# A change to a kernel

A Trainium2 kernel in raw Bass. Each change is traced through the code before it is run; then its result is given, and at the end why.

## The inputs

From the reference program:

~~~python
kernel_name = 'mk_seq_preln_d1_jaxref_r4_9e2440'
~~~

The reference program's inputs, by name, type and shape:

~~~text
L0_attn_x: float32 [2, 1024, 512]
L0_attn_wq: float32 [512, 512]
L0_attn_wk: float32 [512, 128]
L0_attn_wv: float32 [512, 128]
L0_attn_wo: float32 [512, 512]
L0_ffn_gate_W_packed: int32 [4096, 256]
L0_ffn_gate_scales: float32 [4096, 16]
L0_ffn_up_W_packed: int32 [4096, 256]
L0_ffn_up_scales: float32 [4096, 16]
L0_ffn_down_W_packed: int32 [512, 2048]
L0_ffn_down_scales: float32 [512, 128]
~~~

## The kernel

This version passes the check below. Parts that the changes do not touch are left out, as marked.

~~~python
from contextlib import ExitStack
import concourse.bass as bass
import numpy as np
from concourse import mybir
F32 = mybir.dt.float32
F32R = mybir.dt.float32r
BF16 = mybir.dt.bfloat16
FP8 = mybir.dt.float8e5
I32 = mybir.dt.int32
U32 = mybir.dt.uint32
ALU = mybir.AluOpType
ACT = mybir.ActivationFunctionType
AX_X = mybir.AxisListType.X
P = 128
B, T, D = 2, 1024, 512
HEADS, KV_HEADS, HD = 16, 4, 32
REP = HEADS // KV_HEADS
KV = KV_HEADS * HD
MLP, QBLOCK = 4096, 32
TILES = B * T // P
QT_TILES = T // P
DC = D // P
BANK = 512
EPS = 1e-5
MASKED = -1e30
GELU_C, GELU_A = 0.7978845608028654, 0.044715
GROUP = 2 * P
GROUPS = MLP // GROUP
CHUNKS = B * T // BANK
WORDS = D // 2 * GROUP // P
CODE_SCALE = float(2 ** 14)
class Slots:
    def __init__(self, count, period, first, lag):
        self.count, self.period, self.first, self.lag = count, period, first, lag
    def run(self, eng, emit):
        loops = (self.count - self.first) // self.period
        for j in range(self.first):
            emit(0, j)
        with eng.Fori(0, loops) as k:
            for j in range(self.first, self.first + self.period):
                emit(k, j)
        for j in range(self.first, self.count + self.lag - loops * self.period):
            emit(loops, j)
    def live(self, k, j):
        return not isinstance(k, int) or 0 <= self.period * k + j < self.count
def wait(eng, sem, value):
    if not isinstance(value, int) or value > 0:
        eng.wait_ge(sem, value)
def block_kernel(nc, x_in, wq_in, wk_in, wv_in, wo_in, rope_in, codes_in, scales_in, out):
    with ExitStack() as ctx:
        def sem(name):
            return ctx.enter_context(nc.semaphore(name))
        def in_scope(scope):
            return lambda name, cols, dt=F32: scope.enter_context(nc.sbuf_tensor(name, [P, cols], dt))
        sb = in_scope(ctx)
        x_res = sb("x_res", TILES * D)
        ident = sb("ident", P)
        ident_bf = sb("ident_bf", P, BF16)
        causal = sb("causal", P, BF16)
        stats = sb("stats", 2 * 6)
# ... lines 61 to 67 left out
        neg_max = sb("neg_max", 4)
        row_sum = sb("row_sum", 2 * REP)
        inv_sum = sb("inv_sum", REP)
        with ExitStack() as scope_c:
            sb = in_scope(scope_c)
            q_nat = sb("q_nat", KV_HEADS * TILES * P)
# ... lines 74 to 76 left out
            with ExitStack() as scope_ab:
                sb = in_scope(scope_ab)
                v_nat = sb("v_nat", KV_HEADS * TILES * HD)
                k_stack = sb("k_stack", KV_HEADS * TILES * P, F32R)
                with ExitStack() as scope_a:
                    sb = in_scope(scope_a)
                    W = D + 2 * KV
# ... lines 84 to 94 left out
                probs = [sb(f"probs{r}", T) for r in range(4)]
                probs_t = [sb(f"probs_t{r}", BANK) for r in range(4)]
                q_parts = [sb(f"q_parts{r}", REP * 4 * HD, F32R) for r in range(2)]
                q_stack = [sb(f"q_stack{r}", REP * P, F32R) for r in range(2)]
# ... lines 99 to 110 left out
        sb = in_scope(ctx)
# ... lines 112 to 116 left out
        psum = ctx.enter_context(nc.psum_tensor("psum", [P, 8 * BANK], F32))
        def bank(n, cols=BANK, at=0):
            return psum[:, n * BANK + at:n * BANK + at + cols]
        x_in_dma = [sem("x_in_dma0"), sem("x_in_dma1")]
        w_dma, rope_dma, wo_dma = sem("w_dma"), sem("rope_dma"), sem("wo_dma")
        consts = sem("consts")
# ... lines 123 to 126 left out
        a_qkv_ps, a_qkv_sb, a_rope, a_rotated, a_k_hi, a_k_parts, a_kt_ps, a_kt_sb = (sem("a_" + n) for n in (
            "qkv_ps", "qkv_sb", "rope", "rotated", "k_hi", "k_parts", "kt_ps", "kt_sb"))
        b_q_hi, b_q_parts, b_qt_ps, b_qt_sb = sem("b_q_hi"), sem("b_q_parts"), sem("b_qt_ps"), sem("b_qt_sb")
        b_scores, b_max, b_exp, b_pt_ps, b_pt_act, b_pt_dve, b_pv, b_inv, b_out = (sem("b_" + n) for n in (
            "scores", "max", "exp", "pt_ps", "pt_act", "pt_dve", "pv", "inv", "out"))
# ... lines 132 to 142 left out
        def wait_apart(eng, sem, value):
            wait(eng, sem, value)
            if not isinstance(value, int):
                eng.sem_inc(passed[eng.engine])
        def f32(ap):
            return ap.bitcast(F32)
        def by_g(ap, cols):
            return ap.rearrange("p (g c) -> p g c", g=KV_HEADS, c=cols)
        A = Slots(TILES, period=4, first=6, lag=4)
        def x_tile(t):
            return x_res[:, bass.ds(t * D, D)]
        PAIR_STEPS = QT_TILES * REP
        BS = Slots(KV_HEADS * B * PAIR_STEPS, period=PAIR_STEPS, first=8, lag=4)
        def step(k, j):
            s = j % PAIR_STEPS
            return k + j // PAIR_STEPS, s // REP, s % REP, PAIR_STEPS * k + j
        def n_parts(i):
            return -(-(i + 1) // 4)
        PAIR_PARTS = REP * sum(n_parts(i) for i in range(QT_TILES))
        def part(k, j, c=0):
            s = j % PAIR_STEPS
            before = sum(n_parts(r // REP) for r in range(s)) + c
            return PAIR_PARTS * (k + j // PAIR_STEPS) + before, before
        def evacuated(eng, k, j, c, ago):
            n, r = part(k, j, c)
            half = PAIR_PARTS // 2 * (k + j // PAIR_STEPS) + (r - ago) // 2 + 1
            wait(eng, b_pt_dve if (r - ago) % 2 else b_pt_act, half)
        C = Slots(TILES, period=2, first=6, lag=4)
        GROUP_ITEMS = CHUNKS * 2
        DS = Slots(GROUPS * GROUP_ITEMS, period=2 * GROUP_ITEMS, first=GROUP_ITEMS, lag=2)
        PIECE_AT = {2: 0, 4: 1, 6: 2}
        def piece(k, j):
            if j % GROUP_ITEMS in PIECE_AT and DS.live(k, j + GROUP_ITEMS):
                m = PIECE_AT[j % GROUP_ITEMS]
                g = j // GROUP_ITEMS + 1
                return m, g % 2, 6 * k + 3 * g + m
            return None
        def columns(buf, m):
            return buf[:, m * 2 * WORDS:(m + 1) * 2 * WORDS]
        block = ctx.enter_context(nc.Block())
        @block.sync
        def _(sp):
            for u in range(TILES // 2):
                wait(sp, x_in_dma[u % 2], 16 * (u // 2))
                sp.dma_start(x_res[:, u * 2 * D:(u + 1) * 2 * D].rearrange("p (n d) -> p n d", n=2),
                             x_in[u * 2 * P:(u + 1) * 2 * P, :].rearrange("(n p) d -> p n d", p=P)
                             ).then_inc(x_in_dma[u % 2], 16)
            sp.wait_ge(a_kt_sb, TILES)
            sp.wait_ge(a_k_parts, TILES)
            sp.dma_start(wo_raw[:].rearrange("p (c n) -> p c n", c=DC),
                         wo_in.rearrange("(c p) n -> p c n", p=P)).then_inc(wo_dma, 16)
            sp.wait_ge(b_out, KV_HEADS * TILES)
            sp.wait_ge(wo_lo_done, 1)
            def load_group(g):
                sp.dma_start(codes[:], codes_in[bass.ds(g, 1), :, :].rearrange("g p w -> (g p) w")
                             ).then_inc(codes_dma, 16)
                sp.dma_start(scales[:], scales_in[bass.ds(g, 1), :, :].rearrange("g s w -> (g s) w").unsqueeze(1)
                             .broadcast_to([P // 16, 16, 3 * WORDS])).then_inc(scales_dma, 16)
            load_group(0)
            with sp.Fori(1, GROUPS) as g:
                sp.wait_ge(d_w, g * 3)
                load_group(g)
            for j in range(CHUNKS):
                sp.wait_ge(d_acc, 4 * ((GROUPS - 1) * CHUNKS + j + 1))
                sp.dma_start(out[j * BANK:(j + 1) * BANK, :].rearrange("(n p) d -> p n d", p=P),
                             x_res[:, j * 4 * D:(j + 1) * 4 * D].rearrange("p (n d) -> p n d", n=4)
                             ).then_inc(out_dma, 16)
            sp.wait_ge(out_dma, 16 * CHUNKS)
        @block.gpsimd
        def _(pool):
            passed[pool.engine] = waits_of_pool
            pool.memset(minus_half[:], -0.5).then_inc(consts, 1)
            pool.memset(ident[:], 0.0).then_inc(consts, 1)
            pool.memset(ident_bf[:], 0.0).then_inc(consts, 1)
            pool.memset(causal[:], 0.0).then_inc(consts, 1)
            pool.wait_ge(consts, 4)
            for m in (ident, ident_bf):
                pool.affine_select(out=m[:], in_=m[:], compare_op=ALU.not_equal, fill=1.0, base=0,
                                   pattern=[[-1, P]], channel_multiplier=1).then_inc(consts, 1)
            pool.affine_select(out=causal[:], in_=causal[:], compare_op=ALU.is_ge, fill=MASKED, base=0,
                               pattern=[[-1, P]], channel_multiplier=1).then_inc(consts, 1)
            def inverse_deviation(t, r, mean_sem, veps_sem, rstd_sem):
                wait_apart(pool, mean_sem, t + 1)
                pool.tensor_scalar(var_eps[:, r:r + 1], mean_var[:, 2 * r + 1:2 * r + 2], EPS, None,
                                   ALU.add).then_inc(veps_sem, 1)
                pool.wait_ge(veps_sem, t + 1)
                pool.tensor_tensor(rstd[:, r:r + 1], var_eps[:, r:r + 1], minus_half[:],
                                   ALU.pow).then_inc(rstd_sem, 1)
            def slot_a(k, j):
# ... lines 232 to 234 left out
                if A.live(k, j - 3):
                    t, r = t - 3, (j - 3) % 2
                    wait_apart(pool, a_rope, t + 1)
                    wait_apart(pool, a_k_hi, t - 1)
# ... lines 239 to 251 left out
                    parts = k_parts[r][:].rearrange("p (g s d) -> p g s d", g=KV_HEADS, s=4)
                    twice = k_nat[r][:].rearrange("p (g d) -> p g d", d=HD).unsqueeze(2).broadcast_to(
                        [P, KV_HEADS, 2, HD])
                    pool.tensor_copy(parts[:, :, 0:2, :], twice).then_inc(a_k_hi, 1)
                    pool.wait_ge(a_k_hi, t + 1)
                    pool.tensor_tensor(parts[:, :, 2:4, :], twice, f32(parts[:, :, 0:2, :]),
                                       ALU.subtract).then_inc(a_k_parts, 1)
            A.run(pool, slot_a)
            pool.wait_ge(a_kt_sb, TILES)
            units = Slots(KV_HEADS * TILES, period=2, first=2, lag=0)
            def unit(k, j):
                u, r = 2 * k + j, j % 2
                wait_apart(pool, b_qt_ps, u - 1)
                parts = q_parts[r][:].rearrange("p (h a s d) -> p h a s d", h=REP, a=2, s=2)
                twice = q_nat[:, bass.ds(u * P, P)].rearrange("p (h d) -> p h d", h=REP).unsqueeze(2).broadcast_to(
                    [P, REP, 2, HD])
                pool.tensor_copy(parts[:, :, :, 0, :], twice).then_inc(b_q_hi, 1)
                wait_apart(pool, b_q_hi, u + 1)
                pool.tensor_tensor(parts[:, :, :, 1, :], twice, f32(parts[:, :, :, 0, :]),
                                   ALU.subtract).then_inc(b_q_parts, 1)
            units.run(pool, unit)
            pool.wait_ge(b_out, KV_HEADS * TILES)
            def weights_low(m, buf, n):
                pool.wait_ge(d_w_hi, n + 1)
                pool.tensor_tensor(columns(wg_lo[buf], m), w_full[:], f32(columns(wg_hi[buf], m)),
                                   ALU.subtract).then_inc(d_w_lo, 1)
# ... lines 278 to 289 left out
            def slot_d(k, j):
                s = DS.period * k + j
                if p := piece(k, j):
                    weights_low(*p)
                if DS.live(k, j):
                    pool.wait_ge(d_y_hi, s + 1)
                    pool.tensor_tensor(act_lo[j % 4][:], y_buf[j % 2][:], f32(act_hi[j % 4][:]),
                                       ALU.subtract).then_inc(d_y_lo, 1)
            DS.run(pool, slot_d)
        @block.scalar
        def _(act):
# ... lines 301 to 328 left out
            act.wait_ge(wo_dma, 16)
            act.activation(wo_hi[:], wo_raw[:], ACT.Copy).then_inc(wo_hi_done, 1)
            def queries_out(r, u):
                act.wait_ge(b_qt_ps, u + 1)
                wait(act, b_scores, REP * (u - 1))
                act.activation(q_stack[r][:], bank(7), ACT.Copy).then_inc(b_qt_sb, 1)
            queries_out(0, 0)
            def slot_b(k, j):
                if BS.live(k, j):
                    _, i, h, s = step(k, j)
                    keys = (i + 1) * P
                    u = QT_TILES * k + j // REP
                    act.wait_ge(b_max, s + 1)
                    if not isinstance(k, int) or s >= 4:
                        wait(act, b_pt_ps, part(k, j - 3)[0])
                    if h == 0:
                        wait(act, b_out, u - 1)
                    act.activation(probs[j % 4][:, 0:keys], psum[:, j % 2 * 2 * BANK:j % 2 * 2 * BANK + keys], ACT.Exp,
                                   bias=neg_max[:, j % 4:j % 4 + 1],
                                   accum_out=row_sum[:, (i % 2) * REP + h:(i % 2) * REP + h + 1]).then_inc(b_exp, 1)
                if BS.live(k, j - 2):
                    _, i, h, s = step(k, j - 2)
                    for c in range(n_parts(i)):
                        n, r = part(k, j - 2, c)
                        if r % 2 == 0:
                            cols = min(i + 1 - 4 * c, 4) * P
                            act.wait_ge(b_pt_ps, n + 1)
                            wait(act, b_pv, n - 3)
                            act.activation(probs_t[r % 4][:, 0:cols], bank(4, cols), ACT.Copy).then_inc(b_pt_act, 1)
                if j % REP == 1 and BS.live(k, j + 3):
                    queries_out((j + 3) // REP % 2, QT_TILES * k + (j + 3) // REP)
            BS.run(act, slot_b)
            def weights_high(m, buf, n):
                act.wait_ge(d_w, n + 1)
                act.activation(columns(wg_hi[buf], m), w_full[:], ACT.Copy).then_inc(d_w_hi, 1)
# ... lines 364 to 396 left out
        def _(dve):
            passed[dve.engine] = waits_of_dve
            def moments(t, r, r4, stats_sem, mean_sem):
                st = stats[:, 6 * r:6 * r + 6]
                dve.bn_stats(st, x_tile(t)).then_inc(stats_sem, 1)
                wait_apart(dve, stats_sem, t + 1)
                dve.bn_aggr(mean_var[:, 2 * r4:2 * r4 + 2], st).then_inc(mean_sem, 1)
            def normalise(t, r, r4, xn_sem):
                dve.tensor_scalar(xn[r][:], x_tile(t), mean_var[:, 2 * r4:2 * r4 + 1], rstd[:, r4:r4 + 1],
                                  ALU.subtract, ALU.mult).then_inc(xn_sem, 1)
# ... lines 407 to 436 left out
            dve.wait_ge(wo_hi_done, 1)
            dve.tensor_tensor(wo_lo[:], wo_raw[:], f32(wo_hi[:]), ALU.subtract).then_inc(wo_lo_done, 1)
            def slot_b(k, j):
                if BS.live(k, j):
                    _, i, h, s = step(k, j)
                    dve.wait_ge(b_scores, s + 1)
                    dve.tensor_reduce(neg_max[:, j % 4:j % 4 + 1],
                                      psum[:, j % 2 * 2 * BANK:j % 2 * 2 * BANK + (i + 1) * P],
                                      axis=AX_X, op=ALU.max, negate=True).then_inc(b_max, 1)
                if BS.live(k, j - 2):
                    _, i, h, s = step(k, j - 2)
                    for c in range(n_parts(i)):
                        n, r = part(k, j - 2, c)
                        if r % 2 == 1:
                            cols = min(i + 1 - 4 * c, 4) * P
                            dve.wait_ge(b_pt_ps, n + 1)
                            wait(dve, b_pv, n - 3)
                            dve.tensor_copy(probs_t[r % 4][:, 0:cols], bank(5, cols)).then_inc(b_pt_dve, 1)
                if j % REP == 3 and BS.live(k, j - 4):
                    _, i, h, s = step(k, j - 4)
                    u = QT_TILES * k + (j - 4) // REP
                    dve.wait_ge(b_pv, part(k, j - 3)[0])
                    dve.reciprocal(inv_sum[:], row_sum[:, (i % 2) * REP:(i % 2 + 1) * REP]).then_inc(b_inv, 1)
                    dve.wait_ge(b_inv, u + 1)
                    dve.tensor_tensor(q_nat[:, bass.ds(u * P, P)].rearrange("p (h d) -> p h d", d=HD),
                                      bank(6, P).rearrange("p (h d) -> p h d", d=HD),
                                      inv_sum[:].unsqueeze(2).broadcast_to([P, REP, HD]), ALU.mult
                                      ).then_inc(b_out, 1)
            BS.run(dve, slot_b)
            def unpack(m, n, group_count):
                if m == 0:
                    dve.wait_ge(codes_dma, group_count)
                    dve.wait_ge(scales_dma, group_count)
                words = codes[:, m * WORDS:(m + 1) * WORDS].bitcast(U32)
                dve.tensor_scalar(bits_a[:], words, 12, 0xF0000, ALU.logical_shift_left,
                                  ALU.bitwise_and).then_inc(d_bits, 1)
                dve.wait_ge(d_bits, 4 * n + 1)
                dve.scalar_tensor_tensor(bits_b[:], words, 0xF, bits_a[:], ALU.bitwise_and,
                                         ALU.bitwise_or).then_inc(d_bits, 1)
                dve.wait_ge(d_bits, 4 * n + 2)
                dve.scalar_tensor_tensor(bits_a[:], bits_b[:], 3, bits_b[:], ALU.logical_shift_left,
                                         ALU.bitwise_or).then_inc(d_bits, 1)
                dve.wait_ge(d_bits, 4 * n + 3)
                dve.tensor_scalar(bits_b[:], bits_a[:], 1, 0x008E008E, ALU.logical_shift_left,
                                  ALU.bitwise_and).then_inc(d_bits, 1)
                wait_apart(dve, d_bits, 4 * n + 4)
                wait_apart(dve, d_w_lo, n)
                value = bits_b[:].bitcast(FP8).rearrange("p (w b) -> p b w", b=4)
                for nibble in range(2):
                    last = dve.scalar_tensor_tensor(w_full[:, nibble * WORDS:(nibble + 1) * WORDS],
                                                    value[:, 2 * nibble, :], CODE_SCALE,
                                                    scales[:, m * WORDS:(m + 1) * WORDS], ALU.mult, ALU.mult)
                last.then_inc(d_w, 1)
# ... lines 490 to 536 left out
        def _(pe):
            pe.wait_ge(consts, 7)
            pe.wait_ge(w_lo_done, 1)
            def split_product(dst, lhs, rhs, first=True, last=True, n=DC):
                for c in range(n):
                    for q, (a, b) in enumerate(((0, 0), (0, 1), (1, 0))):
                        mm = pe.matmul(dst, lhs(a, c), rhs(b, c), start=first and c == 0 and q == 0,
                                       stop=last and c == n - 1 and q == 2)
                return mm
# ... lines 546 to 571 left out
            A.run(pe, slot_a)
            pe.wait_ge(a_kt_sb, TILES)
            def queries(r, u):
                pe.wait_ge(b_q_parts, u + 1)
                wait(pe, b_qt_sb, u)
                for h in range(REP):
                    tr = pe.transpose(bank(7, P, h * P), f32(q_parts[r][:, h * P:(h + 1) * P]), ident[:])
                tr.then_inc(b_qt_ps, 1)
            queries(0, 0)
            def slot_b(k, j):
                if BS.live(k, j):
                    pair, i, h, s = step(k, j)
                    keys = (i + 1) * P
                    if h == 0:
                        pe.wait_ge(b_qt_sb, QT_TILES * k + j // REP + 1)
                    wait(pe, b_exp, s - 1)
                    lhs = q_stack[i % 2][:, h * P:(h + 1) * P]
                    for at in range(0, keys, BANK):
                        n = min(keys - at, BANK)
                        diagonal = at + n == keys
                        pe.matmul(bank(j % 2 * 2 + at // BANK, n), lhs,
                                  k_stack[:, bass.ds(pair * T + at, n)], start=True, stop=not diagonal)
                        if diagonal:
                            mm = pe.matmul(bank(j % 2 * 2 + at // BANK, P, n - P), ident_bf[:], causal[:],
                                           start=False, stop=True)
                    mm.then_inc(b_scores, 1)
                if j % REP == 1 and BS.live(k, j + 3):
                    queries((j + 3) // REP % 2, QT_TILES * k + (j + 3) // REP)
                if BS.live(k, j - 2):
                    pair, i, h, s = step(k, j - 2)
                    pe.wait_ge(b_exp, s + 1)
                    for c in range(n_parts(i)):
                        n, r = part(k, j - 2, c)
                        evacuated(pe, k, j - 2, c, 2)
                        for kb in range(4 * c, min(4 * c + 4, i + 1)):
                            tr = pe.transpose(bank(4 + r % 2, P, kb % 4 * P),
                                              probs[(j - 2) % 4][:, kb * P:(kb + 1) * P], ident[:])
                        tr.then_inc(b_pt_ps, 1)
                if BS.live(k, j - 3):
                    pair, i, h, s = step(k, j - 3)
                    if h == 0:
                        wait(pe, b_out, QT_TILES * k + (j - 3) // REP)
                    for c in range(n_parts(i)):
                        n, r = part(k, j - 3, c)
                        evacuated(pe, k, j - 3, c, 0)
                        for kb in range(4 * c, min(4 * c + 4, i + 1)):
                            mm = pe.matmul(bank(6, HD, h * HD), probs_t[r % 4][:, kb % 4 * P:(kb % 4 + 1) * P],
                                           v_nat[:, bass.ds(pair * QT_TILES * HD + kb * HD, HD)],
                                           start=h == 0 and kb == 0, stop=h == REP - 1 and kb == i,
                                           skip_group_check=True)
                        mm.then_inc(b_pv, 1)
# ... lines 623 to 684 left out
def rope_tables():
    freqs = (1.0 / np.float32(10000.0) ** (np.arange(0, HD, 2, dtype=np.float32) / np.float32(HD))).astype(np.float32)
    angle = np.arange(T, dtype=np.float32)[:, None] * freqs[None, :]
    cos, sin = np.cos(angle), np.sin(angle)
    q = np.concatenate([cos, cos, sin, -sin], axis=1)
    return np.concatenate([q, q / np.float32(np.sqrt(HD))], axis=1).astype(np.float32)
def kernel(**inputs):
# ... lines 692 to 694 left out
    pair, blocks = P, GROUP // QBLOCK
# ... lines 696 to 710 left out
    args = [nc.dram_tensor(f"in_{n}", v.shape, mybir.dt.from_np(v.dtype), kind="ExternalInput").ap()
            for n, v in arrays.items()]
    out = nc.dram_tensor("out", (B * T, D), F32, kind="ExternalOutput").ap()
# ... lines 714 to 717 left out
~~~

## The check

Each version is built for the chip and then run in the instruction-level simulator with its race detector on. The run must end, and the outputs must be finite and agree with the reference within bounds. A version can fail by a data race, a semaphore race, a deadlock, NaN or inf, wrong values, a read of memory that it has not written, or a refusal by the build. The simulator fills memory that was never written with NaN and refuses most reads of bytes that still belong to an earlier tile.

## Change 1, to the kernel above

~~~diff
--- before.py
+++ after.py
@@ -23,6 +23,7 @@
 BANK = 512
 EPS = 1e-5
 MASKED = -1e30
+VW = 2 * HD + 1
 GELU_C, GELU_A = 0.7978845608028654, 0.044715
 GROUP = 2 * P
 GROUPS = MLP // GROUP
@@ -57,6 +58,7 @@
         ident = sb("ident", P)
         ident_bf = sb("ident_bf", P, BF16)
         causal = sb("causal", P, BF16)
+        causal_t = sb("causal_t", BANK, BF16)
         stats = sb("stats", 2 * 6)
         mean_var = sb("mean_var", 4 * 2)
         var_eps = sb("var_eps", 4)
@@ -65,9 +67,10 @@
         xn = [sb(f"xn{r}", D) for r in range(2)]
         lhs_hi = [sb(f"lhs_hi{r}", D, F32R) for r in range(2)]
         lhs_lo = [sb(f"lhs_lo{r}", D, F32R) for r in range(2)]
-        neg_max = sb("neg_max", 4)
-        row_sum = sb("row_sum", 2 * REP)
-        inv_sum = sb("inv_sum", REP)
+        neg_part = [sb(f"neg_part{r}", REP * 2) for r in range(2)]
+        neg_max = sb("neg_max", REP)
+        max_parts = [sb(f"max_parts{r}", REP * 2, F32R) for r in range(2)]
+        inv_sum = [sb(f"inv_sum{r}", REP) for r in range(2)]
         with ExitStack() as scope_c:
             sb = in_scope(scope_c)
             q_nat = sb("q_nat", KV_HEADS * TILES * P)
@@ -92,10 +95,16 @@
                     k_parts = [sb(f"k_parts{r}", 4 * KV, F32R) for r in range(2)]
                 sb = in_scope(scope_ab)
                 wo_raw = sb("wo_raw", DC * D)
-                probs = [sb(f"probs{r}", T) for r in range(4)]
-                probs_t = [sb(f"probs_t{r}", BANK) for r in range(4)]
+                k_blocks = sb("k_blocks", T, F32R)
+                v_blocks = sb("v_blocks", QT_TILES * VW, F32R)
+                probs = [sb(f"probs{r}", BANK) for r in range(4)]
+                probs_hi = [sb(f"probs_hi{r}", BANK, F32R) for r in range(4)]
+                probs_lo = [sb(f"probs_lo{r}", BANK, F32R) for r in range(4)]
+                out_t = [sb(f"out_t{r}", BANK) for r in range(2)]
+                part_hi = [sb(f"part_hi{r}", P) for r in range(2)]
+                part_lo = [sb(f"part_lo{r}", P) for r in range(2)]
                 q_parts = [sb(f"q_parts{r}", REP * 4 * HD, F32R) for r in range(2)]
-                q_stack = [sb(f"q_stack{r}", REP * P, F32R) for r in range(2)]
+                q_stack = [sb(f"q_stack{r}", REP * P, F32R) for r in range(4)]
             with ExitStack() as scope_d:
                 sb = in_scope(scope_d)
                 xt_hi = sb("xt_hi", DC * B * T, F32R)
@@ -127,8 +136,14 @@
         a_qkv_ps, a_qkv_sb, a_rope, a_rotated, a_k_hi, a_k_parts, a_kt_ps, a_kt_sb = (sem("a_" + n) for n in (
             "qkv_ps", "qkv_sb", "rope", "rotated", "k_hi", "k_parts", "kt_ps", "kt_sb"))
         b_q_hi, b_q_parts, b_qt_ps, b_qt_sb = sem("b_q_hi"), sem("b_q_parts"), sem("b_qt_ps"), sem("b_qt_sb")
-        b_scores, b_max, b_exp, b_pt_ps, b_pt_act, b_pt_dve, b_pv, b_inv, b_out = (sem("b_" + n) for n in (
-            "scores", "max", "exp", "pt_ps", "pt_act", "pt_dve", "pv", "inv", "out"))
+        b_by_query, b_part_max, b_max, b_max_hi, b_max_parts, b_mt_ps, b_mt_sb = (sem("b_" + n) for n in (
+            "by_query", "part_max", "max", "max_hi", "max_parts", "mt_ps", "mt_sb"))
+        b_by_key, b_exp, b_pv = sem("b_by_key"), sem("b_exp"), sem("b_pv")
+        b_hi = [sem("b_hi_even"), sem("b_hi_odd")]
+        b_lo = [sem("b_lo_even"), sem("b_lo_odd")]
+        b_k_block, b_v_hi, b_v_block = sem("b_k_block"), sem("b_v_hi"), sem("b_v_block")
+        b_out_sb, b_out_ps, b_inv, b_scaled, b_out = (sem("b_" + n) for n in (
+            "out_sb", "out_ps", "inv", "scaled", "out"))
         c_attn, c_at_ps, c_at_hi, c_at_lo, c_proj, c_x, c_stats, c_mean, c_veps, c_rstd, c_xn, c_xt_ps, c_xt_hi, \
             c_xt_lo = (sem("c_" + n) for n in ("attn", "at_ps", "at_hi", "at_lo", "proj", "x", "stats", "mean",
                                                "veps", "rstd", "xn", "xt_ps", "xt_hi", "xt_lo"))
@@ -151,22 +166,31 @@
         A = Slots(TILES, period=4, first=6, lag=4)
         def x_tile(t):
             return x_res[:, bass.ds(t * D, D)]
-        PAIR_STEPS = QT_TILES * REP
-        BS = Slots(KV_HEADS * B * PAIR_STEPS, period=PAIR_STEPS, first=8, lag=4)
-        def step(k, j):
-            s = j % PAIR_STEPS
-            return k + j // PAIR_STEPS, s // REP, s % REP, PAIR_STEPS * k + j
+        PAIR_CHUNKS = QT_TILES * (QT_TILES + 1) // 2
+        UNITS = KV_HEADS * B * QT_TILES
+        BS = Slots(KV_HEADS * B * PAIR_CHUNKS, period=PAIR_CHUNKS, first=10, lag=7)
+        FIRST_CHUNK = [i * (i + 1) // 2 for i in range(QT_TILES + 1)]
+        def chunk(k, j):
+            c = j % PAIR_CHUNKS
+            i = max(i for i in range(QT_TILES) if FIRST_CHUNK[i] <= c)
+            pair = k + j // PAIR_CHUNKS
+            return pair, i, c - FIRST_CHUNK[i], QT_TILES * pair + i, PAIR_CHUNKS * k + j
+        def unit_ahead(pair, i, ahead):
+            pair, i = pair + (i + ahead) // QT_TILES, (i + ahead) % QT_TILES
+            u = QT_TILES * pair + i
+            return None if isinstance(u, int) and u >= UNITS else (pair, i, u)
         def n_parts(i):
-            return -(-(i + 1) // 4)
-        PAIR_PARTS = REP * sum(n_parts(i) for i in range(QT_TILES))
-        def part(k, j, c=0):
-            s = j % PAIR_STEPS
-            before = sum(n_parts(r // REP) for r in range(s)) + c
-            return PAIR_PARTS * (k + j // PAIR_STEPS) + before, before
-        def evacuated(eng, k, j, c, ago):
-            n, r = part(k, j, c)
-            half = PAIR_PARTS // 2 * (k + j // PAIR_STEPS) + (r - ago) // 2 + 1
-            wait(eng, b_pt_dve if (r - ago) % 2 else b_pt_act, half)
+            return -(-(i + 1) * P // BANK)
+        PARTS_BEFORE = [REP * sum(n_parts(a) for a in range(i)) for i in range(QT_TILES + 1)]
+        def parts(pair, i):
+            at = [(h, c) for h in range(REP) for c in range(n_parts(i))]
+            return [(PARTS_BEFORE[-1] * pair + PARTS_BEFORE[i] + n, n % 2, h, c, c * BANK,
+                     min((i + 1) * P - c * BANK, BANK)) for n, (h, c) in enumerate(at)]
+        def parts_ahead(pair, i, kb):
+            if not (unit := unit_ahead(pair, i, 2)):
+                return None, []
+            p = parts(*unit[:2])
+            return unit, p[len(p) * kb // (i + 1):len(p) * (kb + 1) // (i + 1)]
         C = Slots(TILES, period=2, first=6, lag=4)
         GROUP_ITEMS = CHUNKS * 2
         DS = Slots(GROUPS * GROUP_ITEMS, period=2 * GROUP_ITEMS, first=GROUP_ITEMS, lag=2)
@@ -179,6 +203,9 @@
             return None
         def columns(buf, m):
             return buf[:, m * 2 * WORDS:(m + 1) * 2 * WORDS]
+        CONSTS_A = 13
+        def half_count(k, j):
+            return PAIR_CHUNKS // 2 * k + j // 2 + 1
         block = ctx.enter_context(nc.Block())
         @block.sync
         def _(sp):
@@ -215,12 +242,21 @@
             pool.memset(ident[:], 0.0).then_inc(consts, 1)
             pool.memset(ident_bf[:], 0.0).then_inc(consts, 1)
             pool.memset(causal[:], 0.0).then_inc(consts, 1)
-            pool.wait_ge(consts, 4)
+            pool.memset(causal_t[:], 0.0).then_inc(consts, 1)
+            for r in range(2):
+                first = by_g(k_parts[r][:], P)[:, :, 0:HD]
+                pool.memset(f32(first), 0.0).then_inc(consts, 1)
+            pool.wait_ge(consts, 7)
+            for r in range(2):
+                pool.memset(f32(by_g(k_parts[r][:], P)[:, :, 0:2]), 1.0).then_inc(consts, 1)
             for m in (ident, ident_bf):
                 pool.affine_select(out=m[:], in_=m[:], compare_op=ALU.not_equal, fill=1.0, base=0,
                                    pattern=[[-1, P]], channel_multiplier=1).then_inc(consts, 1)
             pool.affine_select(out=causal[:], in_=causal[:], compare_op=ALU.is_ge, fill=MASKED, base=0,
                                pattern=[[-1, P]], channel_multiplier=1).then_inc(consts, 1)
+            causal_t3 = causal_t[:].rearrange("p (h q) -> p h q", h=REP)
+            pool.affine_select(out=causal_t3, in_=causal_t3, compare_op=ALU.is_ge, fill=MASKED, base=0,
+                               pattern=[[0, REP], [1, P]], channel_multiplier=-1).then_inc(consts, 1)
             def inverse_deviation(t, r, mean_sem, veps_sem, rstd_sem):
                 wait_apart(pool, mean_sem, t + 1)
                 pool.tensor_scalar(var_eps[:, r:r + 1], mean_var[:, 2 * r + 1:2 * r + 2], EPS, None,
@@ -235,7 +271,7 @@
                 if A.live(k, j - 3):
                     t, r = t - 3, (j - 3) % 2
                     wait_apart(pool, a_rope, t + 1)
-                    wait_apart(pool, a_k_hi, t - 1)
+                    wait_apart(pool, a_k_parts, t - 1)
                     cos, sin = (s[r][:].rearrange("p (h a d) -> p h a d", a=2, d=HD // 2) for s in (by_cos, by_sin))
                     q_out = q_nat[:].rearrange("p (g c) -> p g c", g=KV_HEADS)[:, :, bass.ds(t * P, P)]
                     k_out = k_nat[r][:].rearrange("p (h a d) -> p h a d", a=2, d=HD // 2)
@@ -249,27 +285,69 @@
                     rot.then_inc(a_rotated, 1)
                     wait_apart(pool, a_rotated, t + 1)
                     wait_apart(pool, a_kt_ps, t - 1)
-                    parts = k_parts[r][:].rearrange("p (g s d) -> p g s d", g=KV_HEADS, s=4)
+                    slots = k_parts[r][:].rearrange("p (g s d) -> p g s d", g=KV_HEADS, s=4)
+                    k_in = k_nat[r][:].rearrange("p (g d) -> p g d", d=HD)
                     twice = k_nat[r][:].rearrange("p (g d) -> p g d", d=HD).unsqueeze(2).broadcast_to(
                         [P, KV_HEADS, 2, HD])
-                    pool.tensor_copy(parts[:, :, 0:2, :], twice).then_inc(a_k_hi, 1)
+                    pool.tensor_copy(slots[:, :, 1:3, :], twice).then_inc(a_k_hi, 1)
                     pool.wait_ge(a_k_hi, t + 1)
-                    pool.tensor_tensor(parts[:, :, 2:4, :], twice, f32(parts[:, :, 0:2, :]),
+                    pool.tensor_tensor(slots[:, :, 3, :], k_in, f32(slots[:, :, 1, :]),
                                        ALU.subtract).then_inc(a_k_parts, 1)
             A.run(pool, slot_a)
             pool.wait_ge(a_kt_sb, TILES)
-            units = Slots(KV_HEADS * TILES, period=2, first=2, lag=0)
-            def unit(k, j):
-                u, r = 2 * k + j, j % 2
+            for r in range(2):
+                pool.memset(f32(q_parts[r][:].rearrange("p (h c) -> p h c", h=REP)[:, :, 0:HD]), 0.0).then_inc(consts, 1)
+            v_ones = v_blocks[:].rearrange("p (b c) -> p b c", b=QT_TILES)[:, :, VW - 1:VW]
+            pool.memset(f32(v_ones), 1.0).then_inc(consts, 1)
+            pool.wait_ge(consts, CONSTS_A + 3)
+            def query_parts(pair, i, u):
                 wait_apart(pool, b_qt_ps, u - 1)
-                parts = q_parts[r][:].rearrange("p (h a s d) -> p h a s d", h=REP, a=2, s=2)
-                twice = q_nat[:, bass.ds(u * P, P)].rearrange("p (h d) -> p h d", h=REP).unsqueeze(2).broadcast_to(
-                    [P, REP, 2, HD])
-                pool.tensor_copy(parts[:, :, :, 0, :], twice).then_inc(b_q_hi, 1)
+                slots = q_parts[i % 2][:].rearrange("p (h s d) -> p h s d", h=REP, s=4)
+                q_in = q_nat[:, bass.ds(u * P, P)].rearrange("p (h d) -> p h d", h=REP)
+                pool.tensor_copy(slots[:, :, 1::2, :], q_in.unsqueeze(2).broadcast_to([P, REP, 2, HD])
+                                 ).then_inc(b_q_hi, 1)
                 wait_apart(pool, b_q_hi, u + 1)
-                pool.tensor_tensor(parts[:, :, :, 1, :], twice, f32(parts[:, :, :, 0, :]),
+                pool.tensor_tensor(slots[:, :, 2, :], q_in, f32(slots[:, :, 1, :]),
                                    ALU.subtract).then_inc(b_q_parts, 1)
-            units.run(pool, unit)
+            def pair_block(pair, kb):
+                n = QT_TILES * pair + kb
+                pool.tensor_copy(k_blocks[:, kb * P:(kb + 1) * P], k_stack[:, bass.ds(pair * T + kb * P, P)]
+                                 ).then_inc(b_k_block, 1)
+                v_in = v_nat[:, bass.ds(pair * QT_TILES * HD + kb * HD, HD)]
+                v_hi = v_blocks[:, kb * VW:kb * VW + HD]
+                pool.tensor_copy(v_hi, v_in).then_inc(b_v_hi, 1)
+                wait_apart(pool, b_v_hi, n + 1)
+                pool.tensor_tensor(v_blocks[:, kb * VW + HD:kb * VW + 2 * HD], v_in, f32(v_hi),
+                                   ALU.subtract).then_inc(b_v_block, 1)
+            for i in range(2):
+                query_parts(0, i, i)
+            for kb in range(QT_TILES):
+                pair_block(0, kb)
+            for i in range(2, 4):
+                query_parts(0, i, i)
+            def slot_b(k, j):
+                if BS.live(k, j):
+                    pair, i, kb, u, n = chunk(k, j)
+                    if kb == 0 and (unit := unit_ahead(pair, i, 4)):
+                        query_parts(*unit)
+                if BS.live(k, j - 1) and j % 2 == 1:
+                    r = (j - 1) % 4
+                    n = PAIR_CHUNKS * k + j - 1
+                    pool.wait_ge(b_hi[0], half_count(k, j - 1))
+                    pool.tensor_tensor(probs_lo[r][:], probs[r][:], f32(probs_hi[r][:]),
+                                       ALU.subtract).then_inc(b_lo[0], 1)
+                if BS.live(k, j - 4):
+                    pair, i, kb, u, n = chunk(k, j - 4)
+                    if i == QT_TILES - 1 and unit_ahead(pair, i, 1):
+                        wait_apart(pool, b_pv, n + 1)
+                        pair_block(pair + 1, kb)
+                if BS.live(k, j - 7):
+                    pair, i, kb, u, n = chunk(k, j - 7)
+                    if kb == i:
+                        wait_apart(pool, b_scaled, u + 1)
+                        pool.tensor_tensor(q_nat[:, bass.ds(u * P, P)], part_hi[i % 2][:], part_lo[i % 2][:],
+                                           ALU.add).then_inc(b_out, 1)
+            BS.run(pool, slot_b)
             pool.wait_ge(b_out, KV_HEADS * TILES)
             def weights_low(m, buf, n):
                 pool.wait_ge(d_w_hi, n + 1)
@@ -328,35 +406,36 @@
             A.run(act, slot_a)
             act.wait_ge(wo_dma, 16)
             act.activation(wo_hi[:], wo_raw[:], ACT.Copy).then_inc(wo_hi_done, 1)
-            def queries_out(r, u):
+            def queries_out(pair, i, u):
                 act.wait_ge(b_qt_ps, u + 1)
-                wait(act, b_scores, REP * (u - 1))
-                act.activation(q_stack[r][:], bank(7), ACT.Copy).then_inc(b_qt_sb, 1)
-            queries_out(0, 0)
+                wait(act, b_by_key, PAIR_CHUNKS * (pair - (i < 4)) + FIRST_CHUNK[(i - 4) % 8 + 1])
+                act.activation(q_stack[i % 4][:], bank(5), ACT.Copy).then_inc(b_qt_sb, 1)
+            def maxima_out(pair, i, u):
+                act.wait_ge(b_mt_ps, u + 1)
+                act.activation(q_stack[i % 4][0:2, :], psum[0:2, 5 * BANK:6 * BANK], ACT.Copy).then_inc(b_mt_sb, 1)
+            for i in range(3):
+                queries_out(0, i, i)
+            maxima_out(0, 0, 0)
             def slot_b(k, j):
                 if BS.live(k, j):
-                    _, i, h, s = step(k, j)
-                    keys = (i + 1) * P
-                    u = QT_TILES * k + j // REP
-                    act.wait_ge(b_max, s + 1)
-                    if not isinstance(k, int) or s >= 4:
-                        wait(act, b_pt_ps, part(k, j - 3)[0])
-                    if h == 0:
-                        wait(act, b_out, u - 1)
-                    act.activation(probs[j % 4][:, 0:keys], psum[:, j % 2 * 2 * BANK:j % 2 * 2 * BANK + keys], ACT.Exp,
-                                   bias=neg_max[:, j % 4:j % 4 + 1],
-                                   accum_out=row_sum[:, (i % 2) * REP + h:(i % 2) * REP + h + 1]).then_inc(b_exp, 1)
-                if BS.live(k, j - 2):
-                    _, i, h, s = step(k, j - 2)
-                    for c in range(n_parts(i)):
-                        n, r = part(k, j - 2, c)
-                        if r % 2 == 0:
-                            cols = min(i + 1 - 4 * c, 4) * P
-                            act.wait_ge(b_pt_ps, n + 1)
-                            wait(act, b_pv, n - 3)
-                            act.activation(probs_t[r % 4][:, 0:cols], bank(4, cols), ACT.Copy).then_inc(b_pt_act, 1)
-                if j % REP == 1 and BS.live(k, j + 3):
-                    queries_out((j + 3) // REP % 2, QT_TILES * k + (j + 3) // REP)
+                    pair, i, kb, u, n = chunk(k, j)
+                    act.wait_ge(b_by_key, n + 1)
+                    wait(act, b_pv, n - 3)
+                    act.activation(probs[j % 4][:], bank(2 + j % 2), ACT.Exp).then_inc(b_exp, 1)
+                    if kb == 0 and (unit := unit_ahead(pair, i, 1)):
+                        maxima_out(*unit)
+                    if j % 2 == 0:
+                        act.wait_ge(b_exp, n + 1)
+                        act.activation(probs_hi[j % 4][:], probs[j % 4][:], ACT.Copy).then_inc(b_hi[0], 1)
+                    if kb == i and (unit := unit_ahead(pair, i, 3)):
+                        queries_out(*unit)
+                if BS.live(k, j - 4):
+                    pair, i, kb, u, n = chunk(k, j - 4)
+                    if kb == i:
+                        act.wait_ge(b_pv, n + 1)
+                        wait(act, b_out_ps, u - 1)
+                        act.activation(out_t[i % 2][0:VW, :], bank(4 + 3 * (i % 2))[0:VW, :],
+                                       ACT.Copy).then_inc(b_out_sb, 1)
             BS.run(act, slot_b)
             def weights_high(m, buf, n):
                 act.wait_ge(d_w, n + 1)
@@ -436,32 +515,51 @@
             A.run(dve, slot_a)
             dve.wait_ge(wo_hi_done, 1)
             dve.tensor_tensor(wo_lo[:], wo_raw[:], f32(wo_hi[:]), ALU.subtract).then_inc(wo_lo_done, 1)
+            def part_maxima(pair, i, u, pieces):
+                for n, r, h, c, at, keys in pieces:
+                    dve.wait_ge(b_by_query, n + 1)
+                    dve.tensor_reduce(neg_part[i % 2][:, 2 * h + c:2 * h + c + 1], bank(r, keys), axis=AX_X,
+                                      op=ALU.max, negate=True).then_inc(b_part_max, 1)
+                if pieces and pieces[-1][2] == REP - 1 and pieces[-1][3] == n_parts(i) - 1:
+                    dve.wait_ge(b_part_max, pieces[-1][0] + 1)
+                    each = neg_part[i % 2][:].rearrange("p (h c) -> p h c", h=REP)[:, :, 0:n_parts(i)]
+                    dve.tensor_reduce(neg_max[:], each, axis=AX_X, op=ALU.min).then_inc(b_max, 1)
+                    dve.wait_ge(b_max, u + 1)
+                    wait(dve, b_mt_ps, u - 1)
+                    both = max_parts[i % 2][:].rearrange("p (h s) -> p h s", h=REP)
+                    dve.tensor_copy(both[:, :, 0], neg_max[:]).then_inc(b_max_hi, 1)
+                    dve.wait_ge(b_max_hi, u + 1)
+                    dve.tensor_tensor(both[:, :, 1], neg_max[:], f32(both[:, :, 0]),
+                                      ALU.subtract).then_inc(b_max_parts, 1)
+            for i in range(2):
+                part_maxima(0, i, i, parts(0, i))
             def slot_b(k, j):
                 if BS.live(k, j):
-                    _, i, h, s = step(k, j)
-                    dve.wait_ge(b_scores, s + 1)
-                    dve.tensor_reduce(neg_max[:, j % 4:j % 4 + 1],
-                                      psum[:, j % 2 * 2 * BANK:j % 2 * 2 * BANK + (i + 1) * P],
-                                      axis=AX_X, op=ALU.max, negate=True).then_inc(b_max, 1)
-                if BS.live(k, j - 2):
-                    _, i, h, s = step(k, j - 2)
-                    for c in range(n_parts(i)):
-                        n, r = part(k, j - 2, c)
-                        if r % 2 == 1:
-                            cols = min(i + 1 - 4 * c, 4) * P
-                            dve.wait_ge(b_pt_ps, n + 1)
-                            wait(dve, b_pv, n - 3)
-                            dve.tensor_copy(probs_t[r % 4][:, 0:cols], bank(5, cols)).then_inc(b_pt_dve, 1)
-                if j % REP == 3 and BS.live(k, j - 4):
-                    _, i, h, s = step(k, j - 4)
-                    u = QT_TILES * k + (j - 4) // REP
-                    dve.wait_ge(b_pv, part(k, j - 3)[0])
-                    dve.reciprocal(inv_sum[:], row_sum[:, (i % 2) * REP:(i % 2 + 1) * REP]).then_inc(b_inv, 1)
-                    dve.wait_ge(b_inv, u + 1)
-                    dve.tensor_tensor(q_nat[:, bass.ds(u * P, P)].rearrange("p (h d) -> p h d", d=HD),
-                                      bank(6, P).rearrange("p (h d) -> p h d", d=HD),
-                                      inv_sum[:].unsqueeze(2).broadcast_to([P, REP, HD]), ALU.mult
-                                      ).then_inc(b_out, 1)
+                    pair, i, kb, u, n = chunk(k, j)
+                    unit, pieces = parts_ahead(pair, i, kb)
+                    if unit:
+                        part_maxima(*unit, pieces)
+                if BS.live(k, j - 1) and j % 2 == 0:
+                    r = (j - 1) % 4
+                    dve.wait_ge(b_exp, PAIR_CHUNKS * k + j)
+                    dve.tensor_copy(probs_hi[r][:], probs[r][:]).then_inc(b_hi[1], 1)
+                    dve.wait_ge(b_hi[1], half_count(k, j - 1))
+                    dve.tensor_tensor(probs_lo[r][:], probs[r][:], f32(probs_hi[r][:]),
+                                      ALU.subtract).then_inc(b_lo[1], 1)
+                if BS.live(k, j - 6):
+                    pair, i, kb, u, n = chunk(k, j - 6)
+                    if kb == i:
+                        out3 = bank(6, REP * VW).rearrange("p (h c) -> p h c", h=REP)
+                        inv = inv_sum[i % 2]
+                        dve.wait_ge(b_out_ps, u + 1)
+                        dve.reciprocal(inv[:], out3[:, :, VW - 1]).then_inc(b_inv, 1)
+                        dve.wait_ge(b_inv, u + 1)
+                        wait(dve, b_out, u - 1)
+                        inv3 = inv[:].unsqueeze(2).broadcast_to([P, REP, HD])
+                        for dst, at in ((part_hi, 0), (part_lo, HD)):
+                            last = dve.tensor_tensor(dst[i % 2][:].rearrange("p (h d) -> p h d", h=REP),
+                                                     out3[:, :, at:at + HD], inv3, ALU.mult)
+                        last.then_inc(b_scaled, 1)
             BS.run(dve, slot_b)
             def unpack(m, n, group_count):
                 if m == 0:
@@ -535,7 +633,7 @@
             DS.run(dve, slot_d)
         @block.tensor
         def _(pe):
-            pe.wait_ge(consts, 7)
+            pe.wait_ge(consts, CONSTS_A)
             pe.wait_ge(w_lo_done, 1)
             def split_product(dst, lhs, rhs, first=True, last=True, n=DC):
                 for c in range(n):
@@ -571,55 +669,79 @@
                     tr.then_inc(a_kt_ps, 1)
             A.run(pe, slot_a)
             pe.wait_ge(a_kt_sb, TILES)
-            def queries(r, u):
+            def queries(pair, i, u):
                 pe.wait_ge(b_q_parts, u + 1)
                 wait(pe, b_qt_sb, u)
+                wait(pe, b_mt_sb, u - 2)
                 for h in range(REP):
-                    tr = pe.transpose(bank(7, P, h * P), f32(q_parts[r][:, h * P:(h + 1) * P]), ident[:])
+                    tr = pe.transpose(bank(5, P, h * P), f32(q_parts[i % 2][:, h * P:(h + 1) * P]), ident[:])
                 tr.then_inc(b_qt_ps, 1)
-            queries(0, 0)
+            def maxima(pair, i, u):
+                pe.wait_ge(b_max_parts, u + 1)
+                wait(pe, b_qt_sb, 3 if isinstance(u, int) and u == 0 else u + 2)
+                for h in range(REP):
+                    tr = pe.transpose(psum[0:2, 5 * BANK + h * P:5 * BANK + (h + 1) * P],
+                                      f32(max_parts[i % 2][:, 2 * h:2 * h + 2]), ident[:])
+                tr.then_inc(b_mt_ps, 1)
+            def scores_by_query(pair, i, u, pieces):
+                for n, r, h, c, at, keys in pieces:
+                    if n is pieces[0][0]:
+                        pe.wait_ge(b_qt_sb, u + 1)
+                    wait(pe, b_part_max, n - 1)
+                    diagonal = at + keys == (i + 1) * P
+                    mm = pe.matmul(bank(r, keys), q_stack[i % 4][:, h * P:(h + 1) * P],
+                                   k_stack[:, bass.ds(pair * T + at, keys)], start=True, stop=not diagonal)
+                    if diagonal:
+                        mm = pe.matmul(bank(r, P, keys - P), ident_bf[:], causal[:], start=False, stop=True)
+                    mm.then_inc(b_by_query, 1)
+            for i in range(3):
+                queries(0, i, i)
+            for i in range(2):
+                scores_by_query(0, i, i, parts(0, i))
+            maxima(0, 0, 0)
             def slot_b(k, j):
                 if BS.live(k, j):
-                    pair, i, h, s = step(k, j)
-                    keys = (i + 1) * P
-                    if h == 0:
-                        pe.wait_ge(b_qt_sb, QT_TILES * k + j // REP + 1)
-                    wait(pe, b_exp, s - 1)
-                    lhs = q_stack[i % 2][:, h * P:(h + 1) * P]
-                    for at in range(0, keys, BANK):
-                        n = min(keys - at, BANK)
-                        diagonal = at + n == keys
-                        pe.matmul(bank(j % 2 * 2 + at // BANK, n), lhs,
-                                  k_stack[:, bass.ds(pair * T + at, n)], start=True, stop=not diagonal)
-                        if diagonal:
-                            mm = pe.matmul(bank(j % 2 * 2 + at // BANK, P, n - P), ident_bf[:], causal[:],
-                                           start=False, stop=True)
-                    mm.then_inc(b_scores, 1)
-                if j % REP == 1 and BS.live(k, j + 3):
-                    queries((j + 3) // REP % 2, QT_TILES * k + (j + 3) // REP)
-                if BS.live(k, j - 2):
-                    pair, i, h, s = step(k, j - 2)
-                    pe.wait_ge(b_exp, s + 1)
-                    for c in range(n_parts(i)):
-                        n, r = part(k, j - 2, c)
-                        evacuated(pe, k, j - 2, c, 2)
-                        for kb in range(4 * c, min(4 * c + 4, i + 1)):
-                            tr = pe.transpose(bank(4 + r % 2, P, kb % 4 * P),
-                                              probs[(j - 2) % 4][:, kb * P:(kb + 1) * P], ident[:])
-                        tr.then_inc(b_pt_ps, 1)
+                    pair, i, kb, u, n = chunk(k, j)
+                    if kb == 0:
+                        pe.wait_ge(b_mt_sb, u + 1)
+                    if kb == i:
+                        pe.wait_ge(b_k_block, QT_TILES * pair + kb + 1)
+                    wait(pe, b_exp, n - 1)
+                    mm = pe.matmul(bank(2 + j % 2), k_blocks[:, kb * P:(kb + 1) * P], q_stack[i % 4][:],
+                                   start=True, stop=kb != i)
+                    if kb == i:
+                        mm = pe.matmul(bank(2 + j % 2), ident_bf[:], causal_t[:], start=False, stop=True)
+                    mm.then_inc(b_by_key, 1)
+                    unit, pieces = parts_ahead(pair, i, kb)
+                    if unit:
+                        scores_by_query(*unit, pieces)
                 if BS.live(k, j - 3):
-                    pair, i, h, s = step(k, j - 3)
-                    if h == 0:
-                        wait(pe, b_out, QT_TILES * k + (j - 3) // REP)
-                    for c in range(n_parts(i)):
-                        n, r = part(k, j - 3, c)
-                        evacuated(pe, k, j - 3, c, 0)
-                        for kb in range(4 * c, min(4 * c + 4, i + 1)):
-                            mm = pe.matmul(bank(6, HD, h * HD), probs_t[r % 4][:, kb % 4 * P:(kb % 4 + 1) * P],
-                                           v_nat[:, bass.ds(pair * QT_TILES * HD + kb * HD, HD)],
-                                           start=h == 0 and kb == 0, stop=h == REP - 1 and kb == i,
-                                           skip_group_check=True)
-                        mm.then_inc(b_pv, 1)
+                    pair, i, kb, u, n = chunk(k, j - 3)
+                    if kb == 0:
+                        wait(pe, b_out_sb, u - 1)
+                    if kb == i:
+                        pe.wait_ge(b_v_block, QT_TILES * pair + kb + 1)
+                    r = (j - 3) % 4
+                    pe.wait_ge(b_lo[r % 2], half_count(k, j - 3))
+                    for q, part in enumerate((probs_hi, probs_lo)):
+                        mm = pe.matmul(bank(4 + 3 * (i % 2))[0:VW, :], v_blocks[:, kb * VW:(kb + 1) * VW], part[r][:],
+                                       start=kb == 0 and q == 0, stop=kb == i and q == 1)
+                    mm.then_inc(b_pv, 1)
+                if BS.live(k, j):
+                    pair, i, kb, u, n = chunk(k, j)
+                    if kb == 0 and (unit := unit_ahead(pair, i, 1)):
+                        maxima(*unit)
+                    if kb == i and (unit := unit_ahead(pair, i, 3)):
+                        queries(*unit)
+                if BS.live(k, j - 5):
+                    pair, i, kb, u, n = chunk(k, j - 5)
+                    if kb == i:
+                        pe.wait_ge(b_out_sb, u + 1)
+                        wait(pe, b_scaled, u)
+                        for h in range(REP):
+                            tr = pe.transpose(bank(6, VW, h * VW), out_t[i % 2][0:VW, h * P:(h + 1) * P],
+                                              ident[0:VW, 0:VW])
+                        tr.then_inc(b_out_ps, 1)
             BS.run(pe, slot_b)
             pe.wait_ge(wo_lo_done, 1)
             pe.wait_ge(b_out, KV_HEADS * TILES)
~~~

### Trace

**Step 1. The diff in order.**
- Constants: VW = 65; new tiles `causal_t`, `neg_part`, `max_parts`, two `inv_sum`.
- scope_ab: `k_blocks`, `v_blocks`, narrower `probs`, `probs_hi`/`probs_lo`, `out_t`, `part_hi`/`part_lo`, four `q_stack`.
- Semaphores: new phase-B set; `b_scores`, `b_pt_*` removed.
- Index helpers: 36 chunks per pair, `chunk`, `unit_ahead`, `parts`, `parts_ahead`, `half_count`, `CONSTS_A = 13`.
- Pool: more memsets, new `k_parts` slot layout, `query_parts`, `pair_block`, even low parts, final add.
- Scalar: `queries_out`, `maxima_out` (both read bank 5), exp from banks 2/3, `probs_hi`, `out_t` from banks 4/7.
- Vector: maxima from banks 0/1, odd `probs_hi`/`probs_lo`, normalisation from bank 6.
- Tensor: `queries` and `maxima` into bank 5, scores by query (0/1), by key (2/3), PV (4/7), transposes into 6.
- Partly left out: kernel, slot_a, slot_c, slot_d. They are not guessed at.

**Step 2. Constant counts.** Four memsets, `causal_t` makes 5, two zero memsets make 7, and Pool waits for 7. Two one-memsets make 9, `ident`, `ident_bf` and `causal` make 12, `causal_t` makes 13. PE waits for 13. The later three make 16, matching `CONSTS_A + 3`. PE never waits for 16, so is the ones column of `v_blocks` ordered before PV? Pool waits for 16 before `query_parts`, and PE's `pe.wait_ge(b_q_parts, u + 1)` follows from that.

**Step 3. The arithmetic of the slots.** K holds [1,1,0..], hi, hi, lo. Q holds 0, hi, lo, hi. The product is hi·hi + lo·hi + hi·lo. Rows 0 and 1 of `q_stack` are zero for the by-query pass, then become the high and low parts of the negated maximum. `op=ALU.min` over negated maxima gives the negated overall maximum. `causal_t` keeps q − p ≥ 0, where p is the key: the correct mask. The values are sound.

**Step 4. `k_nat` after the moved wait.** `k_nat[r]` of tile t−2 is read last by the subtraction that increments `a_k_parts`. `wait_apart(pool, a_k_parts, t - 1)` covers tiles 0..t−2.

**Step 5. Probabilities.** Chunk n reuses slot n%4, and ACT's `wait(act, b_pv, n - 3)` proves chunk n−4 complete. DVE's odd `probs_hi` write follows `b_exp` n+1 (`PAIR_CHUNKS * k + j` with chunk j−1), which inherits that wait. For chunk 1 the counts are b_exp 2 and b_hi[1] 1, and `half_count(0,1)` is 1. In a middle pair, k = 3 and chunk index 5 give 54 + 3 = 57, the 57th odd chunk. Even chunks go ACT, then Pool, through `b_hi[0]`. PE's wait on `b_lo[r % 2]` covers both halves.

**Step 6. Maximum buffers.** Can unit u's `neg_max` overwrite race unit u−1's read? VectorE is strict FIFO, as the Trainium skill's "TensorE: Matmul & The Clock Gate" states, and the wait on a later `b_part_max` sits between them. `max_parts[i%2]` waits for `b_mt_ps` u−1, meaning units 0..u−2 are transposed.

**Step 7. Bank 5, startup.** PE emits queries 0, 1, 2, then by-query scores of units 0 and 1, then `maxima(0,0,0)`. Queries 1 and 2 wait for b_qt_sb 1 and 2. `maxima(0)` waits for b_qt_sb 3, so all three query evacuations have finished. That direction is covered.

**Step 8. Bank 5, slot 0.** Unit 0 has i = 0, so kb == 0 and kb == i both hold. PE runs `maxima` for u = 1, then `queries` for u = 3.
- `maxima(1)` waits for b_max_parts 2 and b_qt_sb 3. It writes partitions 0:2 of bank 5 and raises b_mt_ps to 2.
- ACT's `maxima_out(1)` waits for b_mt_ps 2, reads `psum[0:2, 5 * BANK:6 * BANK]`, and raises b_mt_sb to 2.
- `queries(3)` waits for b_q_parts 4, b_qt_sb 3 and `wait(pe, b_mt_sb, u - 2)`, which is 1.

Count 1 proves only that `maxima_out(0)` finished. The evacuation of unit 1 is count 2. Does another wait supply it?

**Step 9. Other paths to that edge.** b_qt_sb 3 was reached before `maxima(1)`. b_q_parts 4 comes from Pool's prologue, whose `query_parts` for u = 3 waits for b_qt_ps 2, `b_q_hi` 4 and earlier block work, none of which involves `b_mt_sb`. Between the last transpose of `maxima(1)` and the first of `queries(3)`, PE has no other wait; the PV block at j−3 is not live. ACT's read therefore has no ordering with the PE write at the same bank, partitions 0:2 and all columns. The Trainium skill's "PSUM — Partial Sum Buffer" says two engines on one bank and quadrant at once collide, without arbitration.

**Step 10. Middle and late trips.** For unit v, PE issues `maxima(v+1)` at kb 0 and `queries(v+3)` at kb = i. The latter needs v+2 evacuations but waits for v+1. For v = 1 (chunks 1 and 2), `queries(4)` waits for b_mt_sb 2 while `maxima(2)` needs 3. PE's by-key wait on `b_exp` n−1 at chunk 2 is 1, completed before that read. With longer units, ACT's later exp can supply the order: at chunk 5, PE waits for b_exp 4, and exp of chunk 3 precedes `maxima_out(3)` in ACT's queue, so it does not. Units with larger i get exp counts issued after the read. The fault at slot 0 needs none of this.

**Step 11. Does execution reach slot 0?** `queries_out` for i = 0..2 has thresholds −21, −15 and −8, so none blocks. DVE completes both prologue maxima, with `b_mt_ps` thresholds −1 and 0. By-key chunk 0 waits for b_mt_sb 1 and b_k_block 1, both supplied. Unit 2's four pieces wait on `b_part_max`, which DVE supplies in its own slot 0. No cycle appears.

**Step 12. Remaining places.** `pair_block` overwrites block kb after unit 7's PV of that chunk. The next pair reads block kb first at kb == i, behind `b_k_block` or `b_v_block`. `out_t` waits for b_out_ps u−1, bank 6 for b_scaled u, `part_hi` for b_out u−1. Banks 4/7 wait for b_out_sb u−1. Bank 6 holds 4·65 = 260 columns, within 512. The 65-column F32R stationary operand breaks no stated rule; the Trainium skill does not say more. The full SBUF total cannot be formed; phase B's visible growth over the freed `probs`/`probs_t` is moderate.

**Step 13. Weighing.** The missing order between `maxima_out(1)` and `queries(3)` on bank 5 stands on every schedule and is met in the first slot of phase B. Wrong maxima could follow but come later. The forecast is a data race, with a small reserve for a build refusal.

Verdict before the run: it fails with a data race (chance of passing: 4 in 100).

### Result

The version failed with a data race.

~~~text
PsumBankConflict: PSUM bank conflict (core 0): Activation READ(psum) and the earlier PE WRITE(psum) both use PSUM bank 5, partitions 0-31, and nothing orders them: the earlier instruction is PE instruction #562 and engine Activation is only synchronized with PE instructions through #558.
Prior Instruction I-4755 :  PE Matmult out=[dt.float32@psum_set+2944:[[4096, 128], [1, 128]]] in=[dt.float32@ident_set:[[128, 128], [1, 128]], dt.float32@q_parts1_set+384:[[512, 128], [1, 128]]] start_tensor_calc=True stop_tensor_calc=True is_transpose=True tile_size=(128, 128) tile_position=(0, 0)  update:S[b_qt_ps]++1
Current Instruction I-1381 : ACT Activation wait:S[b_mt_ps]>=2 out=[dt.float32r@q_stack1_set:[[512, 2], [1, 512]]] in=[dt.float32@psum_set+2560:[[4096, 2], [1, 512]], 0, 1, 0] func=ActivationFunctionType.Copy  update:S[b_mt_sb]++1
~~~

## Trying a fix

Steps 8 and 9 found this fault: PE #562 is the last transpose of `queries(3)`, reading `q_parts1` into bank 5, and the Activation is `maxima_out(1)`, reading the same bank after `b_mt_ps` 2. The wait `u - 2` is one short after startup. Likewise `maxima(63)` wants `b_qt_sb` 65, but `UNITS` allows 64.

~~~diff
--- before.py
+++ after.py
@@ -673,5 +673,5 @@
                 pe.wait_ge(b_q_parts, u + 1)
                 wait(pe, b_qt_sb, u)
-                wait(pe, b_mt_sb, u - 2)
+                wait(pe, b_mt_sb, 0 if isinstance(u, int) and u < 3 else u - 1)
                 for h in range(REP):
                     tr = pe.transpose(bank(5, P, h * P), f32(q_parts[i % 2][:, h * P:(h + 1) * P]), ident[:])
@@ -679,5 +679,5 @@
             def maxima(pair, i, u):
                 pe.wait_ge(b_max_parts, u + 1)
-                wait(pe, b_qt_sb, 3 if isinstance(u, int) and u == 0 else u + 2)
+                wait(pe, b_qt_sb, min(max(u + 2, 3), UNITS) if isinstance(u, int) else u + 2)
                 for h in range(REP):
                     tr = pe.transpose(psum[0:2, 5 * BANK + h * P:5 * BANK + (h + 1) * P],
~~~

`queries(v+3)` now waits for `b_mt_sb` v+2, which includes `maxima_out(v+1)`, the last reader of bank 5. Queries 0 to 2 precede every maximum and keep no wait, so startup cannot deadlock. ACT issues that copy without needing the new queries. The cap at 64 lets `maxima(63)` run after all query evacuations. Later phase B slots, accuracy and the left-out lines of slot_c and slot_d were not reached by the failed run and remain the risk. Chance of passing: 77 in 100.

The patched version passed the check.

The patched version passed in the simulator's check and was not run on a chip. The patch cures the fault: the new count is the copy that empties bank 5. It gives up only the overlap of that copy with the next query transposes, which was the race, and keeps the whole change. The cap at `UNITS` follows from the code, but no run tested either hunk alone. No further printed place needs mending.

## Why change 1 failed

The deciding rule is the bank rule in the message, and the Trainium skill's PSUM page agrees that two engines on one bank and quadrant collide without arbitration. A chip could be harmed: a collision error, wrong reads, or maxima overwritten before the copy. Before the change `queries` was the only writer of its bank in phase B, and its own `wait(pe, b_qt_sb, u)` ordered every evacuation. The second fault has another rule: a wait for more increments than a semaphore ever gets never ends, so PE would hang near the end.

The trace in hindsight. Step 8 decided it, by setting count 1 against the needed 2; step 9 excluded other orders, which settles the doubt whether another wait supplied the edge. Recounted and right: 13 and 16 constants, 57 for the odd chunks, thresholds −21, −15 and −8, and 260 columns in bank 6. Step 11's "No cycle appears" covers only reaching slot 0. The failing version stopped before its last trips, where the trace missed the hang at `maxima(63)`; the patched version caps that wait and ran to the end. Step 12's space remark was an estimate; that the build finished settles the reserve about a build refusal. No deciding step rested on left-out lines.

To carry over. When two producers on PE share a PSUM bank and copies on another engine empty it, write their interleaved order for the first and last units, check that a wait or a chain of waits orders each write after the evacuation just before it, and that no wait asks for more than the total increments.
